# A change to a kernel

A Trainium2 kernel in raw Bass. Each change is traced through the code before it is run; then its result is given, and at the end why.

## The inputs

The reference program's inputs, by name, type and shape:

~~~text
x: float32 [32, 56, 128]
ctx_1024: float32 [32, 1500, 128]
L0_attn_Wq: float32 [128, 128]
L0_attn_Wk: float32 [128, 128]
L0_attn_Wv: float32 [128, 128]
L0_attn_Wa: float32 [128, 16]
L0_attn_Wg: float32 [128, 128]
L0_attn_Wo: float32 [128, 128]
L0_attn_A_log: float32 [16]
L0_attn_dt_bias: float32 [16]
L0_attn_rms_w: float32 [8]
L0_xattn_Wq: float32 [128, 128]
L0_xattn_bq: float32 [128]
L0_xattn_Wk: float32 [128, 128]
L0_xattn_bk: float32 [128]
L0_xattn_Wv: float32 [128, 128]
L0_xattn_bv: float32 [128]
L0_ffn_Wr: float32 [8, 128]
L0_ffn_Wg: float32 [8, 512, 128]
L0_ffn_Wu: float32 [8, 512, 128]
L0_ffn_Wd: float32 [8, 128, 512]
L1_attn_wq: float32 [128, 128]
L1_attn_wk: float32 [128, 128]
L1_attn_wv: float32 [128, 128]
L1_attn_wo: float32 [128, 128]
L1_xattn_Wq: float32 [128, 128]
L1_xattn_bq: float32 [128]
L1_xattn_Wk: float32 [128, 128]
L1_xattn_bk: float32 [128]
L1_xattn_Wv: float32 [128, 128]
L1_xattn_bv: float32 [128]
L1_xattn_Wo: float32 [128, 128]
L1_xattn_bo: float32 [128]
L1_ffn_router_w: float32 [128, 8]
L1_ffn_w1: float32 [8, 128, 512]
L1_ffn_b1: float32 [8, 512]
L1_ffn_w2: float32 [8, 512, 128]
L1_ffn_b2: float32 [8, 128]
L1_ffn_sw1: float32 [128, 512]
L1_ffn_sb1: float32 [512]
L1_ffn_sw2: float32 [512, 128]
L1_ffn_sb2: float32 [128]
~~~

## The kernel

This version passes the check below. Parts that the changes do not touch are left out, as marked.

~~~python
from contextlib import ExitStack
import numpy as np
import concourse.bass as bass
from concourse import mybir
F32 = mybir.dt.float32
F32R = mybir.dt.float32r
ALU = mybir.AluOpType
ACT = mybir.ActivationFunctionType
AX_X = mybir.AxisListType.X
B, L, D = 32, 56, 128
NT = B * L
S = 1500
H, DH = 16, 8
G, HG = 4, 4
# ... lines 15 to 17 left out
ST, SW = 12, S // 12
SB = 500
E, F = 8, 512
# ... lines 21 to 77 left out
    def inc(self, instruction):
        instruction.then_inc(self.sem, 1)
    def wait(self, engine, slot, k=None):
        k = self.per if k is None else k
        engine.wait_ge(self.sem, slot * self.per + (self.credit * self.per + k))
def give(engine, *flows):
    for f in flows:
        engine.sem_inc(f.sem, f.credit * f.per)
def rolled(engine, n, slot, lag=None, slot2=None):
# ... lines 87 to 112 left out
class Shared:
    def semaphore(self, name):
        self.semaphores.append(self.nc.alloc_semaphore(name=name))
        return self.semaphores[-1]
def normalize(g, tag):
    nc = g.nc
    with ExitStack() as ctx:
        sem = lambda n: g.semaphore(f"{tag}_{n}")
        sq = ctx.enter_context(nc.sbuf_tensor(f"{tag}_sq", [128, NT], F32))
        sd = ctx.enter_context(nc.sbuf_tensor(f"{tag}_sd", [128, NT], F32))
        centred, squared, var_done, logged, rooted, normed = (
# ... lines 124 to 155 left out
def setup(g):
    nc = g.nc
    with ExitStack() as ctx:
        stream_in, filled = g.semaphore("stream_in"), g.semaphore("filled")
# ... lines 160 to 191 left out
def retention(g):
    nc, c_ = g.nc, g.c
    with ExitStack() as ctx:
        sem = lambda n: g.semaphore(f"ret_{n}")
        sb = lambda n, s, t=F32: ctx.enter_context(nc.sbuf_tensor(f"ret_{n}", s, t))
# ... lines 197 to 199 left out
        ot = sb("ot", [128, NT])
# ... lines 201 to 203 left out
        projected, squared, summed, rooted, scaled, v_made = (
            sem(n) for n in ("projected", "squared", "summed", "rooted", "scaled", "v_made"))
        a_done, v_step, s_step, sums_begun = sem("a_done"), sem("v_step"), sem("s_step"), sem("sums_begun")
        limited, logged, cleared = sem("limited"), sem("logged"), sem("cleared")
# ... lines 208 to 306 left out
        flow = lambda n, per=1: Flow(sem(n), per)
        v_all = sem("v_all")
        parted, spreadq, dmade, v_copied, d_out, exped, scored, weighed, pved, own = (
# ... lines 310 to 331 left out
                            mm = nc.tensor.matmul(g.ps[:, 4 + k, 0:CW], c_["after"], dm[u][:, 8 * k:8 * k + 8, :], start=False, stop=True)
# ... lines 333 to 401 left out
        with nc.Block() as block:
# ... lines 403 to 426 left out
            def _(dve):
                for c in range(CH):
                    dve.wait_ge(rooted2, c + 1)
                    nc.vector.tensor_tensor(chunk(ot, c), chunk(ot, c), chunk(sq2, c), ALU.mult).then_inc(normed2, 1)
                    dve.wait_ge(normed2, c + 1)
                    dve.wait_ge(gated, c + 1)
                    nc.vector.scalar_tensor_tensor(out=chunk(ot, c), in0=chunk(ot, c), scalar=g.w["rms_w"][:, 0:1], in1=chunk(gt, c),
                                                   op0=ALU.mult, op1=ALU.mult).then_inc(gmul, 1)
# ... lines 435 to 438 left out
def project_back(g, tag, weight, source, bias=None):
    nc = g.nc
    with ExitStack() as ctx:
        projected, added = (g.semaphore(f"{tag}_{n}") for n in ("projected", "added"))
# ... lines 443 to 458 left out
def context_attention(g):
    nc, c_ = g.nc, g.c
    scale = 1.0 / float(np.float32(D) ** 0.5)
    with ExitStack() as ctx:
        sem = lambda n: g.semaphore(f"ctx_{n}")
        flow = lambda n, per=1: Flow(sem(n), per)
        sb = lambda n, s, t=F32: ctx.enter_context(nc.sbuf_tensor(f"ctx_{n}", s, t))
        qq = sb("qq", [128, 2, NT])
        zt = sb("zt", [128, NT])
        q_out, q_done, k_out, k_done = sem("q_out"), sem("q_done"), sem("k_out"), sem("k_done")
        with nc.Block() as block:
            @block.tensor
            def _(pe):
                for c in range(CH):
                    nc.tensor.matmul(g.bank(c)[:, 0:CW], g.w["XWq"][:], chunk(g.xn, c), start=True, stop=True).then_inc(q_out, 1)
                for c in range(CH):
                    pe.wait_ge(q_done, c + 1)
                    nc.tensor.matmul(g.bank(4 + c)[:, 0:CW], g.w["XWkT"][:], chunk(qq[:, 0, :], c), start=True, stop=True).then_inc(k_out, 1)
# ... lines 477 to 483 left out
            def _(act):
                for c in range(CH):
                    act.wait_ge(k_out, c + 1)
                    nc.scalar.copy(chunk(qq[:, 1, :], c), g.bank(4 + c)[:, 0:CW]).then_inc(k_done, 1)
# ... lines 488 to 490 left out
        ct = sb("ct", [128, 3, SB])
# ... lines 492 to 497 left out
        parted, turned, c_copied, scored, peaked, exped, inverted, p_turned, p_copied, pved, divided, z_turned, z_copied = (
# ... lines 499 to 501 left out
        with nc.Block() as block:
# ... lines 503 to 513 left out
            def _(pe):
# ... lines 515 to 518 left out
                def turn_weights(p, u):
                    exped.wait(pe, p)
# ... lines 521 to 526 left out
                def weigh(p, w):
                    z_copied.wait(pe, p - 1)
                    for n in range(3):
                        p_copied.wait(pe, p, n + 1)
                        for t in range(4 * n, 4 * n + 4):
                            for k in range(2):
                                mm = nc.tensor.matmul(g.bank(7)[64 * k:64 * k + L, SUMS], pt[:, t, 64 * k:64 * k + L], cx[w][k][:, t, :],
                                                      start=(t == 0), stop=(t == ST - 1), skip_group_check=True)
                    pved.inc(mm)
                def slot(p, w, f):
# ... lines 537 to 551 left out
                    exped.wait(pe, p - 1)
# ... lines 553 to 569 left out
            def _(act):
                give(act, c_copied, exped)
                def straighten(p, u):
                    if not isinstance(p, int) or p >= 2:
                        scored.wait(act, p - 2)
                    act.dma_start(cd[u][:], g.d["ctxT"][p * 2].rearrange("p (n s) -> p n s", n=3)).then_inc(straight[u], 16)
                def exponentials(p, u):
                    peaked.wait(act, p)
                    p_turned.wait(act, p - 2)
                    inverted.wait(act, p - 2)
                    exped.inc(nc.scalar.activation(pr[u][:].rearrange("p (n s) -> p n s", n=3), g.ps[:, 4:7, 0:SB], ACT.Exp,
                                                   bias=small[:, u, 2:3], scale=scale, accum_out=small[:, u, 3:4]))
                def slot(p, w, f):
                    straighten(p, w % 2)
                    if not (isinstance(p, int) and p == 0):
                        exponentials(p - 1, (w - 1) % 2)
                        scored.wait(act, p - 1)
# ... lines 587 to 592 left out
            def _(dve):
# ... lines 594 to 599 left out
                def copy_weights(p, u):
                    exped.wait(dve, p)
# ... lines 602 to 608 left out
                def divide(p, u):
                    pved.wait(dve, p)
                    inverted.wait(dve, p)
                    z_turned.wait(dve, p - 1)
                    divided.inc(v.tensor_scalar(z[:], g.bank(7)[:, SUMS], small[:, u, 4:5], None, ALU.mult))
                def peaks(p, u):
                    scored.wait(dve, p)
                    exped.wait(dve, p - 2)
                    c = g.bank(6)[:, SB + 4:SB + 5]
                    peaked.inc(v.tensor_reduce(small[:, u, 0:1], g.ps[:, 4:7, 0:SB], mybir.AxisListType.XY, ALU.max))
                    peaked.wait(dve, p, 1)
                    peaked.inc(v.tensor_tensor(small[:, u, 1:2], small[:, u, 0:1], c, ALU.add))
                    peaked.wait(dve, p, 2)
                    peaked.inc(v.tensor_scalar(small[:, u, 2:3], c, small[:, u, 1:2], scale, ALU.subtract, ALU.mult))
                def slot(p, w, f):
                    u = w % 2
                    scored.wait(dve, p - 2)
# ... lines 626 to 636 left out
                divide(PAIRS - 1, 1)
                copy_sums(PAIRS - 1)
                z_copied.wait(dve, PAIRS - 1)
        project_back(g, "ctxo", g.w["XWv"][:], zt[:], g.w["Xbv"][:, 0:1])
class Ahead:
    def __init__(self, g, ctx, tag, n, fetch):
        nc = g.nc
# ... lines 644 to 649 stand in the diff
        self.xh, self.xl = sb("xh", [128, NT], F32R), sb("xl", [128, NT], F32R)
        self.loaded = [sem(f"loaded{u}") for u in range(2)]
        self.x_high, self.x_low, self.rounding, self.kept = sem("x_high"), sem("x_low"), sem("rounding"), sem("kept")
        self.w_high, self.w_low = Flow(sem("w_high"), n), Flow(sem("w_low"), n)
    def load(self, sp, e, u):
# ... lines 655 to 665 left out
        self.w_low.inc(pool.tensor_tensor(self.wl[u][:, k, :], self.raw[u][:, k, :], self.wh[u][:, k, :].bitcast(F32), ALU.subtract))
def choose(g, tag, router, ahead, capacity=None):
    nc, c_ = g.nc, g.c
    with ExitStack() as ctx:
        sem = lambda n: g.semaphore(f"{tag}_{n}")
# ... lines 671 to 676 stand in the diff
        rank = spread(c_["rank"], 1, TT)
        tiles = lambda k: g.bank(k)[:, 0:TT * E].rearrange("p (t e) -> p t e", e=E)
        with nc.Block() as block:
            @block.tensor
            def _(pe):
                for t in range(TT):
                    mm = nc.tensor.matmul(g.bank(0)[:, t * E:t * E + E], g.xn[:, t * 128:t * 128 + 128], router, start=True, stop=True)
# ... lines 684 to 695 left out
            def _(pool):
                give(pool, ahead.w_high, ahead.w_low)
                for c in range(CH):
                    pool.wait_ge(ahead.x_high, c + 1)
                    nc.gpsimd.tensor_tensor(chunk(ahead.xl, c), chunk(g.xn, c), chunk(ahead.xh, c).bitcast(F32), ALU.subtract).then_inc(ahead.x_low, 1)
                for k in range(ahead.n):
                    ahead.high(nc.gpsimd, 0, 0, 0, k)
                    ahead.low(nc.gpsimd, 0, 0, k)
                pool.wait_ge(ahead.x_low, CH)
            @block.scalar
            def _(act):
                for c in range(CH):
                    nc.scalar.copy(chunk(ahead.xh, c), chunk(g.xn, c)).then_inc(ahead.x_high, 1)
                act.wait_ge(centred, 1)
                nc.scalar.activation(sc[:], tmp[:], ACT.Exp).then_inc(exped, 1)
# ... lines 711 to 723 stand in the diff
                v = nc.vector
                def step(instruction):
                    count[0] += 1
                    instruction.then_inc(stepped, 1)
                    dve.wait_ge(stepped, count[0])
                dve.wait_ge(logits_out, 1)
                step(v.tensor_reduce(row[:, 0, :], tiles(0), AX_X, ALU.max))
                v.tensor_tensor(tmp[:], tiles(0), wide(0), ALU.subtract).then_inc(centred, 1)
                dve.wait_ge(exped, 1)
# ... lines 733 to 773 left out
                v.tensor_tensor(w1[:], w1[:], wide(5), ALU.mult).then_inc(ready, 1)
def experts_relu(g, ahead):
# ... lines 776 to 778 left out
    with ExitStack() as ctx:
        sem = lambda n: g.semaphore(f"ffn_{n}")
        flow = lambda n, per=1: Flow(sem(n), per)
        sb = lambda n, s, t=F32: ctx.enter_context(nc.sbuf_tensor(f"ffn_{n}", s, t))
# ... lines 783 to 794 left out
        with nc.Block() as block:
            @block.sync
            def _(sp):
                def slot(e, u, h):
# ... lines 799 to 801 left out
                    if not later(e):
                        sp.wait_ge(ahead.kept, 16)
                    sp.dma_start(cb[u][:], spread(g.ct9_dram[e], 0, 128)).then_inc(weights[u], 16)
                rolled(sp, E, slot)
            @block.gpsimd
            def _(pool):
# ... lines 808 to 829 left out
                added.wait(pool, E - 1)
# ... lines 831 to 875 left out
            def _(dve):
# ... lines 877 to 882 left out
                def weigh(e, u, h, c):
                    down_out.wait(dve, e, FT * c + FT)
                    added.wait(dve, *((e, c) if c else (e - 1, CH)))
                    if c == 0:
                        dve.wait_ge(weights[u], 16 * h + 16)
                    weighted.inc(v.tensor_tensor(ow[:], g.bank(c)[:, 0:CW], chunk(cb[u], c), ALU.mult))
# ... lines 889 to 905 left out
def experts0(g):
    with ExitStack() as ctx:
# ... lines 908 to 912 left out
        ahead = Ahead(g, ctx, "ffn", 3, fetch)
        choose(g, "top0", g.w["FWrT"][:], ahead)
        experts_relu(g, ahead)
def causal_attention(g):
    nc, c_ = g.nc, g.c
    scale = DH ** -0.5
    with ExitStack() as ctx:
        sem = lambda n: g.semaphore(f"rot_{n}")
        flow = lambda n, per=1: Flow(sem(n), per, 4 if n in ("centred", "divided") else 2)
        sb = lambda n, s, t=F32: ctx.enter_context(nc.sbuf_tensor(f"rot_{n}", s, t))
        qt, va = sb("qt", [128, NT]), sb("va", [128, B, D])
        kt, ot = sb("kt", [128, NT]), sb("ot", [128, NT])
# ... lines 925 to 930 left out
        with nc.Block() as block:
# ... lines 932 to 951 left out
            def _(pool):
                nc.gpsimd.tensor_copy(unit[:], c_["ident"]).then_inc(laid, 1)
                nc.gpsimd.tensor_copy(hidden4[:].rearrange("p (h i) -> p h i", h=HG), spread(c_["hide"], 1, HG)).then_inc(laid, 1)
# ... lines 955 to 960 left out
            def _(act):
                for n in range(8):
                    act.wait_ge(v_made, n + 1)
                    nc.scalar.copy(va[:, 4 * n:4 * n + 4, :], g.bank(4 + n % 4)[:, 0:4 * D].rearrange("p (b d) -> p b d", d=D)).then_inc(v_kept, 1)
                act.wait_ge(v_kept, 8)
            @block.vector
            def _(dve):
                n = 0
                for c in range(CH):
                    for to in (qt[:], kt[:]):
# ... lines 971 to 974 left out
                        nc.vector.tensor_tensor(wide(turned[:, 1, :]), wide(g.bank(2 * (n % 2) + 1)[:, 0:CW]), by("sin"), ALU.mult).then_inc(half, 1)
# ... lines 976 to 984 left out
        parted, spreadk, v_copied, scored, peaked, centred, exped, summed, divided, p_turned, p_copied, pved, own = (
# ... lines 986 to 990 left out
        with nc.Block() as block:
            @block.gpsimd
            def _(pool):
                give(pool, spreadk, divided)
                def slot(p, u, w, scores, weights, sums, outputs):
                    if scores:
                        scored.wait(pool, p - 2)
                        k = kt[:, bass.ds(p * (2 * L), 2 * L)].rearrange("p (k i) -> p k i", k=2)
                        spreadk.inc(nc.gpsimd.tensor_tensor(kb[u][:], spread(k, 2, HG), head_mask4(c_, 2), ALU.mult))
                    if sums:
                        q, v = p - 2, (w + 2) % 4
                        summed.wait(pool, q)
# ... lines 1003 to 1006 left out
            def _(pe):
                give(pe, scored, p_turned, pved)
                def slot(p, u, w, scores, weights, sums, outputs):
# ... lines 1010 to 1020 left out
                    if outputs:
                        q = p - 3
                        p_copied.wait(pe, q)
                        v_copied.wait(pe, q)
                        own.wait(pe, q - 1)
# ... lines 1026 to 1046 left out
            def _(act):
                give(act, parted, v_copied, exped, p_copied, even_out)
                def slot(p, u, w, scores, weights, sums, outputs):
                    if scores:
                        scored.wait(act, p - 2)
# ... lines 1052 to 1068 left out
                    if outputs:
                        q = p - 3
                        pved.wait(act, q)
                        own.wait(act, q - 2)
# ... lines 1073 to 1075 left out
            def _(dve):
                give(dve, peaked, centred, summed, own)
                def slot(p, u, w, scores, weights, sums, outputs):
                    by_head = g.ps[:, 0:G, 0:HG * L].rearrange("p n (h i) -> p n h i", i=L)
                    if scores:
                        scored.wait(dve, p)
                        centred.wait(dve, p - 4)
                        peaked.inc(nc.vector.tensor_reduce(st[:, w, 0, :].rearrange("p (n h) -> p n h", n=G), by_head, AX_X, ALU.max))
                        peaked.wait(dve, p)
# ... lines 1085 to 1087 left out
                    if weights:
                        q = p - 1
                        exped.wait(dve, q)
# ... lines 1091 to 1093 left out
                        summed.wait(dve, q, 1)
                        summed.inc(nc.vector.reciprocal(st[:, v, 2, :], st[:, v, 1, :]))
                    if outputs:
# ... lines 1097 to 1099 left out
                        own.inc(nc.vector.tensor_tensor(ot[:, bass.ds(q * (2 * L), 2 * L)], g.bank(7)[:, 0:2 * L], even[1 - u][:], ALU.add))
                staged4(dve, PAIRS, slot)
                own.wait(dve, PAIRS - 1)
        project_back(g, "roto", g.w["RwoT"][:], ot[:])
def head_attention(g):
    nc, c_ = g.nc, g.c
    scale = DH ** -0.5
    QW = HG * L
# ... lines 1108 to 1115 stand in the diff
        flow = lambda n, per=1: Flow(sem(n), per)
        sb = lambda n, s, t=F32: ctx.enter_context(nc.sbuf_tensor(f"hat_{n}", s, t))
        ct = [sb(f"ct{u}", [128, S]) for u in range(2)]
        kf, kl = sb("kf", [128, S]), sb("kl", [128, S], F32R)
        kh = [sb(f"kh{u}", [128, S], F32R) for u in range(2)]
        qm = [sb(f"qm{u}", [128, H, L], F32R) for u in range(2)]
        k3 = [sb(f"k3{u}", [128, G, S], F32R) for u in range(2)]
# ... lines 1123 to 1144 stand in the diff
                def spread_queries():
                    for n, part in enumerate((g.xn, g.xn, ql)):
                        if n == 0:
                            sp.wait_ge(q_full, CH)
                        if n == 2:
# ... lines 1150 to 1152 left out
                def slot(p, u, h, keys, maxima, sums):
                    if keys:
                        v_out.wait(sp, p - 2)
                        k_out.wait(sp, p - 2)
                        sp.dma_start(ct[u][:], g.d["ctxT"][p]).then_inc(loaded[u], 16)
                    if isinstance(p, int) and p == 1:
                        spread_queries()
                    if maxima:
                        q = p - 1
                        k_high.wait(sp, q)
                        k_low.wait(sp, q)
                        scored.wait(sp, q - 2)
                        for n, part in enumerate((kh[1 - u], kl, kh[1 - u])):
                            for j in range(G):
                                sp.dma_start(k3[1 - u][32 * n:32 * n + 32, j, :].bitcast(F32), part[32 * j:32 * j + 32, :].bitcast(F32)).then_inc(placed[1 - u], 16)
                staged(sp, B, slot)
            @block.tensor
            def _(pe):
                give(pe, v_out, peak_out, top_out, k_out, scored, summed, sum_out)
                for c in range(CH):
# ... lines 1173 to 1179 stand in the diff
                    if place not in PLACES[i]:
                        return
                    m = BEFORE[i] + PLACES[i].index(place)
                    r, c = peak_of(m)
                    if m == 0:
                        qm_made.wait(pe, q)
                    if r == 0:
                        k_high.wait(pe, q, c + 1)
                    peaked.wait(pe, *((q, m - 1) if m >= 2 else (q - 1, PEAKS)))
                    if m == 1:
                        shifted.wait(pe, q - 1)
                    peak_out.inc(nc.tensor.matmul(g.bank(PK + m % 2)[:, 0:SB], qm[u][:].rearrange("p h i -> p (h i)")[:, r * 128:r * 128 + 128],
                                                  kh[u][:, c * SB:(c + 1) * SB], start=True, stop=True))
                def weigh(q, u, t):
                    exped.wait(pe, q, t + 1)
                    if t == 0:
                        picked.wait(pe, q - 1)
                        v_copied.wait(pe, q)
                    for n, w in ((0, 3), (3, 1)):
# ... lines 1199 to 1205 stand in the diff
                    exped.wait(pe, *((q, t - 1) if t >= 2 else (q - 1, ST - 1 + t)))
                    for j in range(G):
                        mm = nc.tensor.matmul(g.bank(2 * (t % 2) + j // 2)[0:SW, (j % 2) * QW:(j % 2 + 1) * QW],
                                              k3[u][:, j, t * SW:(t + 1) * SW], q3[u][:, j, :], start=True, stop=True)
                    scored.inc(mm)
# ... lines 1211 to 1216 stand in the diff
                        mm = nc.tensor.matmul(g.bank(MISC)[0:SW, (i % 4) * D:(i % 4 + 1) * D], ct[u][:, i * SW:(i + 1) * SW],
                                              g.w["HWvT"][:], start=True, stop=True)
                    v_out.inc(mm)
                def some_keys(p, u, h, n):
# ... lines 1221 to 1272 stand in the diff
                    for n in range(2):
                        mm = nc.tensor.matmul(g.bank(c)[:, 0:CW], g.w[f"HWo{n}"][:], chunk(ot[:, n, :], c), start=(n == 0), stop=(n == 1))
# ... lines 1275 to 1310 stand in the diff
                pool.wait_ge(q_full, CH)
                def slot(p, u, h, keys, maxima, sums):
                    if maxima:
                        q = p - 1
                        if isinstance(p, int) and p == 1:
                            pool.wait_ge(q_in, 12 * 16)
                        scored.wait(pool, q - 2)
# ... lines 1318 to 1321 left out
                    if keys:
                        peak_out.wait(pool, p - 2)
                        qm_made.inc(nc.gpsimd.tensor_tensor(qm[u][:], spread(g.xn[:, bass.ds(p * L, L)], 1, H), spread(c_["head_of"], 2, L), ALU.mult))
                        if not isinstance(p, int) or p >= 1:
                            pool.wait_ge(placed[1 - u], 12 * 16 * (h + u))
                        for n in range(3):
                            cols = slice(n * SB, (n + 1) * SB)
                            k_high.wait(pool, p, n + 1)
                            k_full.wait(pool, p, n + 1)
# ... lines 1331 to 1333 left out
            def _(dve):
# ... lines 1335 to 1342 left out
                v.memset(g.bank(PV), 0.0).then_inc(filled, 1)
                for u in range(2):
                    v.memset(q3[u][96:128].bitcast(F32), 0.0).then_inc(filled, 1)
                    v.memset(vs[u][:, :, :, DH:V9], 1.0).then_inc(filled, 1)
                    v.memset(k3[u][96:128].bitcast(F32), 1.0).then_inc(filled, 1)
                def pick(q):
                    summed.wait(dve, q)
                    picked.wait(dve, q - 1)
                    own.inc(v.tensor_tensor(om[:], g.bank(PV)[:, 0:3 * L].rearrange("p (h i) -> p h i", h=3),
                                            spread(c_["head_of_three"], 2, L), ALU.mult))
                    own.wait(dve, q)
                    normed.wait(dve, q - 1)
                    picked.inc(v.tensor_reduce(on[:, 0, :], om[:].rearrange("p h i -> p i h"), AX_X, ALU.add))
                    picked.inc(v.tensor_copy(on[:, 1, :], g.bank(PV)[:, 3 * L:4 * L]))
# ... lines 1357 to 1387 stand in the diff
                            dve.wait_ge(filled, 7)
                        shifted.inc(v.tensor_tensor(q3[1 - u][96:96 + ROWS].rearrange("p g c -> p (g c)").rearrange("p (r x) -> p r x", r=ROWS),
# ... lines 1390 to 1395 stand in the diff
                for c in range(CH):
                    for n in range(2):
                        t = v.tensor_scalar(chunk(ot[:, n, :], c), chunk(ot[:, n, :], c), g.w["Hbv2"][:, n:n + 1], None, ALU.add)
                    t.then_inc(biased, 1)
                for c in range(CH):
# ... lines 1401 to 1422 left out
def experts_silu(g, ahead):
# ... lines 1424 to 1427 left out
    with ExitStack() as ctx:
        sem = lambda n: g.semaphore(f"moe_{n}")
        flow = lambda n, per=1: Flow(sem(n), per)
        sb = lambda n, s, t=F32: ctx.enter_context(nc.sbuf_tensor(f"moe_{n}", s, t))
# ... lines 1432 to 1445 left out
        with nc.Block() as block:
            @block.sync
            def _(sp):
                sp.wait_ge(tenthed, 1)
                sp.dma_start(g.ct9_dram[E:N], tenth[:]).then_inc(ahead.kept, 16)
                def slot(e, u, h):
# ... lines 1452 to 1455 left out
                    if isinstance(e, int) and e == 0:
                        sp.wait_ge(ahead.kept, 32)
                    sp.dma_start(cb[u][:], spread(g.ct9_dram[e], 0, 128)).then_inc(weights[u], 16)
# ... lines 1459 to 1521 left out
            def _(dve):
# ... lines 1523 to 1529 left out
                def weigh(e, u, h, c):
                    down_out.wait(dve, e, FT * c + FT)
                    added.wait(dve, *((e, c) if c else (e - 1, CH)))
                    if c == 0:
                        dve.wait_ge(weights[u], 32 * h + 32)
                    weighted.inc(v.scalar_tensor_tensor(out=ow[:], in0=g.bank(c)[:, 0:CW], scalar=b1[u][:, FT:FT + 1], in1=chunk(cb[u], c),
                                                        op0=ALU.add, op1=ALU.mult))
                    weighted.wait(dve, e, c + 1)
                    added.inc(v.tensor_tensor(chunk(g.xt, c), chunk(g.xt, c), ow[:], ALU.add))
# ... lines 1539 to 1550 left out
def experts1(g):
    with ExitStack() as ctx:
# ... lines 1553 to 1556 left out
        ahead = Ahead(g, ctx, "moe", 2, fetch)
# ... lines 1558 to 1594 left out
def decoder(nc, d, out, upto=99):
    g = Shared()
    g.nc, g.d, g.small = nc, d, list(SMALL)
    with ExitStack() as ctx:
        g.semaphores = []
        sb = lambda n, s, t=F32: ctx.enter_context(nc.sbuf_tensor(n, s, t))
        g.xt, g.xn = sb("xt", [128, NT]), sb("xn", [128, NT])
        _, at = constants()
        g.consts = sb("constants", [128, sum(w for _, w in at.values())])
        g.c = {k: g.consts[:, a:a + w] for k, (a, w) in at.items()}
        g.w = {n: sb(f"w_{n}", list(d[n].shape)) for n in g.small}
# ... lines 1606 to 1612 stand in the diff
                  (normalize, "n3"), (experts0,), (normalize, "n4"), (causal_attention,),
                  (normalize, "n5"), (head_attention,), (normalize, "n6"), (experts1,)]
        for f, *a in (stages[:upto] if isinstance(upto, int) else stages[upto[0]:upto[1]]):
            f(g, *a)
            if len(g.semaphores) > 70:
# ... lines 1618 to 1637 left out
~~~

## The check

Each version is built for the chip and then run in the instruction-level simulator with its race detector on. The run must end, and the outputs must be finite and agree with the reference within bounds. A version can fail by a data race, a semaphore race, a deadlock, NaN or inf, wrong values, a read of memory that it has not written, or a refusal by the build. The simulator fills memory that was never written with NaN and refuses most reads of bytes that still belong to an earlier tile.

## Change 1, to the kernel above

~~~diff
--- before.py
+++ after.py
@@ -644,6 +644,7 @@
         sem = lambda name: g.semaphore(f"{tag}_{name}")
         sb = lambda name, s, t=F32: ctx.enter_context(nc.sbuf_tensor(f"{tag}_{name}", s, t))
         self.n, self.fetch = n, fetch
+        self.ct = sb("ct", [E, NT])
         self.raw = [sb(f"raw{u}", [128, n, F]) for u in range(2)]
         self.wh = [sb(f"wh{u}", [128, n, F], F32R) for u in range(2)]
         self.wl = [sb(f"wl{u}", [128, n, F], F32R) for u in range(2)]
@@ -671,6 +672,7 @@
         sb = lambda n: ctx.enter_context(nc.sbuf_tensor(f"{tag}_{n}", [128, TT, E], F32))
         sc, hot1, hot2, rest, tmp, w1, w2, pos1, pos2, scan = (sb(n) for n in ("sc", "hot1", "hot2", "rest", "tmp", "w1", "w2", "pos1", "pos2", "scan"))
         row = ctx.enter_context(nc.sbuf_tensor(f"{tag}_row", [128, 8, TT], F32))
+        ct = ahead.ct
         logits_out, centred, exped, stepped, counted, ready, weights_out, copied = (
             sem(n) for n in ("logits_out", "centred", "exped", "stepped", "counted", "ready", "weights_out", "copied"))
         wide = lambda r: spread(row[:, r, :], 2, E)
@@ -711,13 +713,13 @@
                 act.wait_ge(weights_out, 1)
                 for k in range(4):
                     n = min(4, TT - 4 * k) * 128
-                    nc.scalar.copy(g.ct[:, k * 512:k * 512 + n], g.bank(5 + k if k < 3 else 0)[0:E, 0:n]).then_inc(copied, 1)
+                    nc.scalar.copy(ct[:, k * 512:k * 512 + n], g.bank(5 + k if k < 3 else 0)[0:E, 0:n]).then_inc(copied, 1)
                 act.wait_ge(copied, 4)
             @block.sync
             def _(sp):
                 ahead.load(sp, 0, 0)
                 sp.wait_ge(copied, 4)
-                sp.dma_start(g.ct9_dram[0:E], g.ct[:]).then_inc(ahead.kept, 16)
+                sp.dma_start(g.ct9_dram[0:E], ct[:]).then_inc(ahead.kept, 16)
             @block.vector
             def _(dve):
                 count = [0]
@@ -1108,8 +1110,8 @@
     V9 = DH + 1
     ROWS = H * L // 128
     PEAKS = ROWS * 3
-    IT = ST // 2
-    PLACES = [(0, 1, 2, 3), (1, 2, 3), (0, 1, 2, 3), (1, 2, 3), (0, 1, 2, 3), (0, 1, 2)]
+    IT = ST // 4
+    PLACES = [(0, 2, 3, 4, 5, 6, 7, 8), (0, 1, 2, 3, 4, 5, 6, 7), (0, 1, 2, 3, 4)]
     BEFORE = [sum(len(a) for a in PLACES[:i]) for i in range(IT)]
     with ExitStack() as ctx:
         sem = lambda n: g.semaphore(f"hat_{n}")
@@ -1123,22 +1125,22 @@
         q3 = [sb(f"q3{u}", [128, G, QW], F32R) for u in range(2)]
         qs = sb("qs", [96, G, NT])
         vs = [sb(f"vs{u}", [SW, ST, H, V9]) for u in range(2)]
-        pb = [sb(f"pb{k}", [SW, H * L]) for k in range(4)]
-        tops, top = sb("tops", [128, ROWS, 3]), sb("top", [128, ROWS])
-        om, on, rc = sb("om", [128, 3, L]), sb("on", [128, 2, L]), sb("rc", [128, 2, L])
+        pb = [sb(f"pb{k}", [SW, H * L]) for k in range(6)]
+        tops, top_ = sb("tops", [128, ROWS, 3]), sb("top", [128, ROWS])
+        om, on, rc = sb("om", [128, 3, L]), sb("on", [128, 2, L]), sb("rc", [128, 2 * L])
         ot = sb("ot", [128, 2, NT])
         loaded, placed = ([sem(f"{n}{u}") for u in range(2)] for n in ("loaded", "placed"))
         (qm_made, k_full, v_out, v_copied, q_spread, peak_out, peaked, topped, top_out, shifted, k_out, k_high, k_low,
-         scored, exped, summed, own, picked, sum_out, inverted, normed) = (flow(n, k) for n, k in (
+         scored, exped, summed, own, picked, sum_out, logged, inverted, normed) = (flow(n, k) for n, k in (
             ("qm_made", 1), ("k_full", 3), ("v_out", 3), ("v_copied", 3), ("q_spread", 1), ("peak_out", PEAKS), ("peaked", PEAKS),
             ("topped", 1), ("top_out", 1), ("shifted", 1), ("k_out", 3), ("k_high", 3), ("k_low", 3),
-            ("scored", ST), ("exped", ST), ("summed", ST), ("own", 1), ("picked", 2), ("sum_out", 1), ("inverted", 1), ("normed", 1)))
+            ("scored", ST), ("exped", ST), ("summed", ST), ("own", 1), ("picked", 2), ("sum_out", 1), ("logged", 1), ("inverted", 1), ("normed", 1)))
         projected, filled, added, biased = sem("projected"), sem("filled"), sem("added"), sem("biased")
         q_out, q_full, q_high, q_low, q_in = (sem(n) for n in ("q_out", "q_full", "q_high", "q_low", "q_in"))
         MISC, PV, PK, LAST = 7, 6, 4, 5
         qh, ql = ot[:, 0, :].bitcast(F32R), ot[:, 1, :]
         peak_of = lambda m: (m % ROWS, m // ROWS)
-        from_third = lambda p: not isinstance(p, int) or p >= 3
+        reached = lambda p, n: not isinstance(p, int) or p >= n
         with nc.Block() as block:
             @block.sync
             def _(sp):
@@ -1173,7 +1175,7 @@
                     nc.tensor.matmul(g.bank(c)[:, 0:CW], g.w["HWqT"][:], chunk(g.xn, c), start=True, stop=True).then_inc(q_out, 1)
                 def sum_weights(q):
                     picked.wait(pe, q)
-                    inverted.wait(pe, q - 1)
+                    logged.wait(pe, q - 1)
                     nc.tensor.matmul(g.bank(MISC)[:, 0:L], c_["spread_sum"], on[:, 0, :], start=True, stop=True)
                     sum_out.inc(nc.tensor.matmul(g.bank(MISC)[:, L:2 * L], c_["spread_sum4"], on[:, 1, :], start=True, stop=True))
                 def peak(q, u, i, place):
@@ -1199,7 +1201,7 @@
                         for j in range(G):
                             mm = nc.tensor.matmul(g.bank(PV)[32 * j:32 * j + V9 * w, n * L:(n + w) * L],
                                                   vs[u][:, t, HG * j + n:HG * j + n + w, :].rearrange("p h e -> p (h e)"),
-                                                  pb[t % 4][:, (HG * j + n) * L:(HG * j + n + w) * L],
+                                                  pb[t % 6][:, (HG * j + n) * L:(HG * j + n + w) * L],
                                                   start=(t == 0 and n == 0), stop=(t == ST - 1), skip_group_check=True)
                     summed.inc(mm)
                 def score(q, u, t):
@@ -1211,6 +1213,7 @@
                 def values(q, u, n):
                     if n == 0:
                         k_full.wait(pe, q)
+                        logged.wait(pe, q - 3)
                     else:
                         v_copied.wait(pe, q, n)
                     for i in range(4 * n, 4 * n + 4):
@@ -1221,52 +1224,65 @@
                     if n == 0:
                         pe.wait_ge(loaded[u], 16 * h + 16)
                         v_copied.wait(pe, p - 1)
-                        inverted.wait(pe, p - 3)
                     else:
                         k_full.wait(pe, p, n)
                     k_out.inc(nc.tensor.matmul(g.bank(MISC)[:, 0:SB], g.w["HWkT"][:], ct[u][:, n * SB:(n + 1) * SB], start=True, stop=True))
                 def slot(p, u, h, keys, maxima, sums):
                     for i in range(IT):
-                        if maxima:
-                            peak(p - 1, 1 - u, i, 0)
-                        if sums:
-                            if i == 0:
-                                if isinstance(p, int) and p == 2:
-                                    pe.wait_ge(filled, 7)
-                                q_spread.wait(pe, p - 2)
-                                shifted.wait(pe, p - 2)
-                                pe.wait_ge(placed[u], 12 * 16 * h)
-                            score(p - 2, u, 2 * i)
-                        if maxima:
-                            peak(p - 1, 1 - u, i, 1)
-                        if sums:
-                            score(p - 2, u, 2 * i + 1)
-                        if maxima:
-                            peak(p - 1, 1 - u, i, 2)
-                            if i < 3:
-                                values(p - 1, 1 - u, i)
-                        if keys and i >= 3 and i < IT - 1:
-                            some_keys(p, u, h, i - 3)
-                        if maxima:
-                            peak(p - 1, 1 - u, i, 3)
+                        def top(place):
+                            if maxima:
+                                peak(p - 1, 1 - u, i, place)
+                        def key_tile(t):
+                            if sums:
+                                score(p - 2, u, t)
+                        top(0)
+                        if sums and i == 0:
+                            if isinstance(p, int) and p == 2:
+                                pe.wait_ge(filled, 7)
+                            q_spread.wait(pe, p - 2)
+                            shifted.wait(pe, p - 2)
+                            pe.wait_ge(placed[u], 12 * 16 * h)
+                        key_tile(4 * i)
+                        top(1)
+                        if i == 0 and reached(p, 4):
+                            if maxima:
+                                k_full.wait(pe, p - 1)
+                            else:
+                                v_copied.wait(pe, p - 2)
+                            sum_weights(p - 4)
+                        if i == 1 and maxima:
+                            values(p - 1, 1 - u, 2)
+                        if i == 2 and keys:
+                            some_keys(p, u, h, 1)
+                        top(2)
+                        key_tile(4 * i + 1)
+                        top(3)
+                        top(4)
                         if sums and i >= 1:
-                            weigh(p - 2, u, 2 * i - 2)
-                            weigh(p - 2, u, 2 * i - 1)
-                        elif sums and from_third(p):
-                            weigh(p - 3, 1 - u, ST - 2)
-                            weigh(p - 3, 1 - u, ST - 1)
+                            for t in range(4 * i - 4, 4 * i):
+                                weigh(p - 2, u, t)
+                        elif sums and reached(p, 3):
+                            for t in range(ST - 4, ST):
+                                weigh(p - 3, 1 - u, t)
                         if maxima and i == IT - 1:
                             topped.wait(pe, p - 1)
-                            top_out.inc(nc.tensor.matmul(g.bank(LAST)[96:96 + ROWS, 0:128], top[:], c_["minus_ident"], start=True, stop=True))
-                        if keys and i == IT - 1:
-                            some_keys(p, u, h, i - 3)
-                        if i == 2 and sums and from_third(p):
-                            if maxima:
-                                v_copied.wait(pe, p - 1)
-                            sum_weights(p - 3)
+                            top_out.inc(nc.tensor.matmul(g.bank(LAST)[96:96 + ROWS, 0:128], top_[:], c_["minus_ident"], start=True, stop=True))
+                        top(5)
+                        key_tile(4 * i + 2)
+                        top(6)
+                        if i == 0 and maxima:
+                            values(p - 1, 1 - u, 0)
+                        if i >= 1 and keys:
+                            some_keys(p, u, h, 2 * i - 2)
+                        top(7)
+                        key_tile(4 * i + 3)
+                        top(8)
+                        if i == 0 and maxima:
+                            values(p - 1, 1 - u, 1)
                 staged(pe, B, slot)
-                weigh(B - 1, 1, ST - 2)
-                weigh(B - 1, 1, ST - 1)
+                for t in range(ST - 4, ST):
+                    weigh(B - 1, 1, t)
+                sum_weights(B - 2)
                 sum_weights(B - 1)
                 pe.wait_ge(biased, CH)
                 for c in range(CH):
@@ -1275,36 +1291,60 @@
                     mm.then_inc(projected, 1)
             @block.scalar
             def _(act):
-                give(act, v_copied, k_full, k_high, exped)
+                give(act, v_copied, k_full, k_high, exped, logged, inverted)
                 for c in range(CH):
                     act.wait_ge(q_full, c + 1)
                     nc.scalar.copy(chunk(qh, c), chunk(g.xn, c)).then_inc(q_high, 1)
+                def invert(q):
+                    sum_out.wait(act, q)
+                    normed.wait(act, q - 1)
+                    logged.inc(nc.scalar.activation(rc[:], g.bank(MISC)[:, 0:2 * L], ACT.Ln))
+                    logged.wait(act, q)
+                    inverted.inc(nc.scalar.activation(rc[:], rc[:], ACT.Exp, scale=-1.0))
+                def exponential(q, t):
+                    scored.wait(act, q, t + 1)
+                    summed.wait(act, *((q, t - 5) if t >= 6 else (q - 1, ST - 5 + t)))
+                    exped.inc(nc.scalar.activation(pb[t % 6][:].rearrange("p (n i) -> p n i", n=2), g.ps[0:SW, 2 * (t % 2):2 * (t % 2) + 2, 0:2 * QW],
+                                                   ACT.Exp, scale=scale))
+                def copy_values(q, u, n):
+                    v_out.wait(act, q, n + 1)
+                    if n == 0:
+                        summed.wait(act, q - 2)
+                    v_copied.inc(nc.scalar.copy(vs[u][:, 4 * n:4 * n + 4, :, 0:DH],
+                                                g.bank(MISC)[0:SW, :].rearrange("p (t h e) -> p t h e", t=4, e=DH)))
+                def copy_keys(p, u, h, n):
+                    if n == 0:
+                        peak_out.wait(act, p - 2)
+                        if reached(p, 2):
+                            act.wait_ge(placed[u], 12 * 16 * h)
+                    k_out.wait(act, p, n + 1)
+                    k_high.inc(nc.scalar.activation(kh[u][:, n * SB:(n + 1) * SB], g.bank(MISC)[:, 0:SB], ACT.Identity, bias=g.w["Hbk"][:, 0:1]))
+                    k_low.wait(act, p - 1, n + 1)
+                    k_full.inc(nc.scalar.activation(kf[:, n * SB:(n + 1) * SB], g.bank(MISC)[:, 0:SB], ACT.Identity, bias=g.w["Hbk"][:, 0:1]))
                 def slot(p, u, h, keys, maxima, sums):
                     for i in range(IT):
                         if sums:
-                            q = p - 2
-                            for t in (2 * i, 2 * i + 1):
-                                scored.wait(act, q, t + 1)
-                                summed.wait(act, *((q, t - 3) if t >= 4 else (q - 1, ST - 3 + t)))
-                                exped.inc(nc.scalar.activation(pb[t % 4][:].rearrange("p (n i) -> p n i", n=2), g.ps[0:SW, 2 * (t % 2):2 * (t % 2) + 2, 0:2 * QW],
-                                                               ACT.Exp, scale=scale))
-                        if maxima and i < 3:
-                            v_out.wait(act, p - 1, i + 1)
-                            if i == 0:
-                                summed.wait(act, p - 3)
-                            v_copied.inc(nc.scalar.copy(vs[1 - u][:, 4 * i:4 * i + 4, :, 0:DH],
-                                                        g.bank(MISC)[0:SW, :].rearrange("p (t h e) -> p t h e", t=4, e=DH)))
-                        if keys and i >= 3:
-                            n = i - 3
-                            if n == 0:
-                                peak_out.wait(act, p - 2)
-                                if not isinstance(p, int) or p >= 2:
-                                    act.wait_ge(placed[u], 12 * 16 * h)
-                            k_out.wait(act, p, n + 1)
-                            k_high.inc(nc.scalar.activation(kh[u][:, n * SB:(n + 1) * SB], g.bank(MISC)[:, 0:SB], ACT.Identity, bias=g.w["Hbk"][:, 0:1]))
-                            k_low.wait(act, p - 1, n + 1)
-                            k_full.inc(nc.scalar.activation(kf[:, n * SB:(n + 1) * SB], g.bank(MISC)[:, 0:SB], ACT.Identity, bias=g.w["Hbk"][:, 0:1]))
+                            exponential(p - 2, 4 * i)
+                        if i == 0 and reached(p, 4):
+                            invert(p - 4)
+                        if i == 1 and maxima:
+                            copy_values(p - 1, 1 - u, 2)
+                        if i == 2 and keys:
+                            copy_keys(p, u, h, 1)
+                        if sums:
+                            exponential(p - 2, 4 * i + 1)
+                            exponential(p - 2, 4 * i + 2)
+                        if i == 0 and maxima:
+                            copy_values(p - 1, 1 - u, 0)
+                        if i >= 1 and keys:
+                            copy_keys(p, u, h, 2 * i - 2)
+                        if sums:
+                            exponential(p - 2, 4 * i + 3)
+                        if i == 0 and maxima:
+                            copy_values(p - 1, 1 - u, 1)
                 staged(act, B, slot)
+                invert(B - 2)
+                invert(B - 1)
             @block.gpsimd
             def _(pool):
                 give(pool, q_spread, qm_made, k_low)
@@ -1357,31 +1397,33 @@
                 def divide(q):
                     if isinstance(q, int) and q == 0:
                         dve.wait_ge(q_in, 12 * 16)
-                    sum_out.wait(dve, q)
-                    inverted.inc(v.reciprocal(rc[:], g.bank(MISC)[:, 0:2 * L].rearrange("p (n i) -> p n i", n=2)))
                     inverted.wait(dve, q)
-                    normed.inc(v.tensor_tensor(ot[:, :, bass.ds(q * L, L)], on[:], rc[:], ALU.mult))
-                give(dve, peaked, topped, shifted, own, picked, inverted, normed)
+                    normed.inc(v.tensor_tensor(ot[:, :, bass.ds(q * L, L)], on[:], rc[:].rearrange("p (n i) -> p n i", n=2), ALU.mult))
+                give(dve, peaked, topped, shifted, own, picked, normed)
                 def slot(p, u, h, keys, maxima, sums):
                     for i in range(IT):
-                        if sums and from_third(p):
-                            if i == 1:
-                                pick(p - 3)
-                            if i == 3:
-                                divide(p - 3)
                         if maxima:
                             q = p - 1
                             for m in range(BEFORE[i], BEFORE[i] + len(PLACES[i])):
+                                if m == 3 and reached(p, 4):
+                                    divide(p - 4)
+                                if m == 4 and reached(p, 3):
+                                    pick(p - 3)
                                 peak_out.wait(dve, q, m + 1)
                                 if m == 0:
                                     topped.wait(dve, q - 1)
                                 r, n = peak_of(m)
                                 peaked.inc(v.tensor_reduce(tops[:, r, n:n + 1], g.bank(PK + m % 2)[:, 0:SB], AX_X, ALU.max))
+                    if not maxima:
+                        if reached(p, 4):
+                            divide(p - 4)
+                        if sums:
+                            pick(p - 3)
                     if maxima:
                         q = p - 1
                         peaked.wait(dve, q)
                         top_out.wait(dve, q - 1)
-                        topped.inc(v.tensor_reduce(top[:], tops[:], AX_X, ALU.max))
+                        topped.inc(v.tensor_reduce(top_[:], tops[:], AX_X, ALU.max))
                         top_out.wait(dve, q)
                         scored.wait(dve, q - 2)
                         if isinstance(q, int) and q <= 1:
@@ -1390,6 +1432,7 @@
                                                     spread(g.bank(LAST)[96:96 + ROWS, 0:128], 1, ROWS),
                                                     spread(c_["own_chunk"][96:96 + ROWS, 0:ROWS], 2, 128), ALU.mult))
                 staged(dve, B, slot)
+                divide(B - 2)
                 pick(B - 1)
                 divide(B - 1)
                 normed.wait(dve, B - 1)
@@ -1606,7 +1649,6 @@
         g.eps_ln, g.eps_rms, g.eps_alpha = sb("eps_ln", [128, 1]), sb("eps_rms", [128, 1]), sb("eps_alpha", [128, 1])
         g.ps = ctx.enter_context(nc.psum_tensor("banks", [128, 8, 512], F32))
         g.bank = lambda k: g.ps[:, k, :]
-        g.ct = sb("ct", [E, NT])
         g.ct9_dram = nc.dram_tensor("all_expert_weights", [E + 1, NT], F32).ap()
         setup(g)
         stages = [(normalize, "n1"), (finish_weights,), (retention,), (normalize, "n2"), (context_attention,),
~~~

### Trace

1. Hunks in order.
 - `Ahead` gains `self.ct = sb("ct", [E, NT])`. `choose` binds `ct = ahead.ct`; the ACT copies and the SP store use it.
 - `head_attention`: `IT` goes from 6 to 3, with new `PLACES`/`BEFORE`.
 - `pb` goes from 4 to 6 buffers, `top` becomes `top_`, `rc` becomes [128, 2L], and a flow `logged` is added.
 - PE: `sum_weights` waits `logged`, `weigh` reads `pb[t % 6]`, `values` waits `logged`, `some_keys` loses its `inverted` wait, and the slot is reordered.
 - ACT: new `invert` (Ln, then Exp), and the slot is reordered.
 - DVE: no reciprocal; `divide(p - 4)` and `pick(p - 3)` sit among the peaks.
 - `g.ct` leaves `decoder`.

2. Space and the moved `ct`. `g.ct` held 1792*4 = 7168 bytes per partition. Two more `pb` of 16*56*4 = 3584 bytes make 7168, so the head stage is level. `rc` keeps 448 bytes. The expert stages exchange a permanent 7168 for one in `Ahead`. ACT writes `ct` in four pieces (512, 512, 512, 256 columns = 1792), and SP waits `copied` at 4 before the store. `Ahead` is built in the caller's context before `choose`, so `ct` outlives the store, and the experts wait `ahead.kept`. Any use of `g.ct` in an omitted line cannot be seen; every printed one is replaced.

3. Peaks. H*L/128 = 7 rows, `PEAKS` = 21. `PLACES` has 8+8+5 = 21 entries and `BEFORE` = [0, 8, 16]. PE calls places 0..8 in order, so m runs 0..20. In i=2 the last is place 4 (m=20, bank 4), before `top_out`. Does `top_out` hit bank 5 while DVE reads m=19? `topped.wait(pe, p - 1)` follows `peaked.wait(dve, q)` over all 21, and the next m=1 waits `shifted`. Closed. The inner `top` reads `i` inside its own iteration; the matmul takes `top_`.

4. Score and `pb` ring. Score t uses banks 0-1 or 2-3 and waits exponential t-2. Exponential t writes `pb[t % 6]`; for t>=6 it waits `summed` at t-5, meaning weigh 0..t-6. For t<6 it waits count 7+t of the previous sequence, weigh 6+t, and 12 is a multiple of 6. At t=2 that is weigh 8 of q-1; at t=11, weigh 5. Both name the last user of the buffer, so the ring is right.

5. Does that ring deadlock with the new order? A middle slot p:
 - PE: s0, sum(p-4), s1, weigh(p-3, 8..11), s2, values 0, s3, values 1.
 - PE: s4, values 2, s5, weigh 0..3, s6, keys 0, s7.
 - PE: s8, keys 1, s9, weigh 4..7, top_out, s10, keys 2, s11.
 - ACT: e0, invert, e1, e2, cv0, e3, cv1.
 - ACT: e4, cv2, e5, e6, ck0, e7.
 - ACT: e8, ck1, e9, e10, ck2, e11.

 e2 needs weigh 8, ahead of s2. s4 needs e2. Weigh 3 needs e3, which stands behind cv0, whose values 0 precedes s3. Values 1 needs cv0, values 2 needs cv1. e6 needs weigh 0, ahead of s6. Weigh 7 needs e7, behind ck0, whose keys 0 precedes s7. e10 needs weigh 4, ahead of s10. Keys 1 needs ck0 and keys 2 needs ck1, both ahead. Each ACT wait is met by an earlier PE entry, and the reverse, so no cycle between these two.

6. DVE inside that. Places in i=0 are 0,2,3,4,5,6,7,8, so m=3 is place 4, before weigh(p-3), and m=4 is place 5, after it. DVE runs `divide(p - 4)` before m=3. It needs `invert(p - 4)`, behind e0; PE issued s0 and sum(p-4) earlier. `pick(p - 3)` before m=4 needs `summed` of weigh(p-3, 11), and PE reaches that having needed only two peaks, for m=3. PE m=5 needs m=3 reduced, m=6 needs m=4, after the pick. Weigh(p-2, 0) needs `picked(p - 3)`, in i=1. No cycle.

7. `MISC`, bank 7, writers in PE order:
 - sum(p-4) waits `k_full(p - 1)`, the last read of the preceding slot.
 - Values 0 waits `k_full(p-1)` and `logged(q - 3)` with q=p-1, hence p-4, the sum just issued.
 - Values 1 and 2 wait `v_copied` 1 and 2; keys 0 waits `v_copied(p - 1)`, all three; keys 1 and 2 wait `k_full`.

 The removed `inverted.wait(pe, p - 3)` in keys guarded a sum that now precedes the values. At p=33 there are no keys or maxima: `v_copied.wait(pe, p - 2)` names sequence 31, the bank's last user. After the loop sum(30) waits `logged(29)`, sum(31) `logged(30)`. The Ln reads all 112 columns before `logged`, so the bank is free then.

8. `rc` and `on`. The Trainium skill's VectorE page says a same-engine read after write needs a semaphore; is ACT's in-place Exp protected in the same way? `logged.wait(act, q)` stands between. Next Ln waits `normed(q-1)`, so DVE has read `rc`. `pick(q)` rewrites `on` after `normed(q-1)`, which implies `inverted`, hence `sum_out`, hence PE finished reading. `divide` waits `inverted(q)`; its rearranged `rc` is [128, 2, 56], matching `on`. ACT may read PSUM and write fp32 to SBUF.

9. Values of Ln. A zero sum would have made the old reciprocal infinite, and zero times it NaN, so passing code has no zero here. Sums of exponentials are positive, so exp(-ln x) = 1/x. The coefficients of `spread_sum` are left out. The skill's accuracy table gives exp a 400 ulp budget, near 5e-5 relative; the check's bounds are not printed.

10. Credits. `give(act, ..., logged, inverted)` and DVE's list without `inverted` put credit and increments on one engine. The lowest new slot is `logged.wait(pe, q - 3)` at q=0, slot -3; the old `inverted.wait(pe, p - 3)` also reached -3. `copy_values` waits `summed(q - 2)`; weigh(p-3) is earlier than values 0, so `vs` is free.

11. First and last trips. p=3 picks 0; p=4 sums and divides 0; p=33 picks 30 and divides 29. The tail does divide 30, pick 31, divide 31, while PE runs weigh 31, sum 30, sum 31 and ACT invert 30, 31. Pick 31 needs `normed(30)`, and sum(30) does not need pick 31. Complete.

12. `divide` waits `q_in` only when `q` is a Python 0, now at p=4. `staged` is left out; if p=4 is in the rolled part, that wait vanishes although `ql` lies in `ot`. Is the DMA read of `ql` then unordered with the write? Pool waits `q_in` at 192 in slot 1, PE waits `q_spread(0)` before score 0, then exponential, weigh, `summed`, pick, sum, invert and divide follow. The chain orders it either way. It also has to be that no register slot runs below 4 under `reached(p, 4)`. Slots 0 and 2 are tested as ints, and an even two-slot roll would begin at 4; that stays unseen.

13. Weighing. No fault is established. The riskiest new access is ACT's Ln on bank 7 against values 0, closed by `logged.wait(pe, q - 3)`; next is the `ot` write, closed by the `q_spread` chain. Residual doubt lies in `staged` and unseen uses of `g.ct`. The forecast is a pass.

Verdict before the run: it passes the check (chance of passing: 83 in 100).

### Result

The version passed the check. It also gave the right result on a Trainium2 chip.

## Why change 1 passed

A near version failed with a data race:

~~~text
PsumBankConflict: PSUM bank conflict (core 0): PE WRITE(banks) and the earlier Activation READ(banks) both use PSUM bank 7, partitions 0-31, and nothing orders them: the earlier instruction is Activation instruction #1191 and engine PE is only synchronized with Activation instructions through #1189.
Prior Instruction I-8851 : ACT Activation wait:S[hat_k_low]>=R[Activation_tmp_8744] out=[dt.float32@hat_kf_set+1000:[[1500, 128], [1, 500]]] in=[dt.float32@banks_set+3584:[[4096, 128], [1, 500]], dt.float32@w_Hbk_set:[[1, 128], [1, 1]], 1, 0] func=ActivationFunctionType.Identity  update:S[hat_k_full]++1
[cut]
~~~

From that version to this one:

~~~diff
--- before.py
+++ after.py
@@ -1246,6 +1246,8 @@
                         top(1)
                         if i == 0 and reached(p, 4):
-                            if keys:
+                            if maxima:
                                 k_full.wait(pe, p - 1)
+                            else:
+                                v_copied.wait(pe, p - 2)
                             sum_weights(p - 4)
                         if i == 1 and maxima:
~~~

The tightest place is PSUM bank 7 (`MISC`) at the start of a slot. `sum_weights(p - 4)` now writes it in i=0, while the last reader of the slot before may still be `copy_keys(..., 2)` on ACT.

The printed version puts `k_full.wait(pe, p - 1)` under `if maxima:`. The near version had it under `if keys:`. At p=32 keys are over (they run for p=0..31) but maxima still run, so the near version issued `sum_weights(28)` without that wait.

The message fits. Its prior read writes `hat_kf_set+1000`, so n=2, reads `banks_set+3584` = 7*512, and increments `hat_k_full`. PE's nearest link to ACT is likely score 0's `exped` count of 11, the exponential 10 just ahead of that key copy's two activations, which matches #1189 against #1191. The PE instruction is not named, but `sum_weights(28)` is the likely one.

At p=33 the `else` waits `v_copied(31)`, the last user there. In the old kernel the sum stood at i=2, behind `v_copied.wait(pe, p - 1)` where maxima ran.

The deciding rule is the message's: two engines on one bank and 32-partition quadrant need an order. The PSUM page says the chip does not arbitrate and raises `PSUM_COLLISION`; no run of the near version on a chip is shown.

The trace in hindsight. Step 7 decided it: sum(p-4) "waits `k_full(p - 1)`, the last read of the preceding slot", with the p=33 branch tested separately. It did not run p=32, the slot that separates the two versions, though its wait covers that slot. Step 13 ranks Ln against values 0 as riskiest; the near run shows sum against the key copy was the exposed pair.

Steps 10 and 12 leaned on the left-out `Flow` credit and `staged`, step 9 on left-out `spread_sum` and unprinted bounds, step 2 on unseen uses of `g.ct`. The pass, with a right result on a chip, settles these for this version.

To carry over. When a write to a shared PSUM bank moves to the front of a pipelined slot, check the guard of its wait in the draining slots: a wait that covers the read must run wherever the previous slot still read that bank, not only where the current slot has the same kind of work.
